# A change to a kernel

A Trainium2 kernel in Tile for eight cores. Each change is traced through the code before it is run; then its result is given, and at the end why.

## The inputs

From the reference program:

~~~python
kernel_name = 'mk_adaln_d2_jaxref_r8_e86b7f'
~~~

The reference program's inputs, by name, type and shape, before any split over the cores:

~~~text
L0_attn_x: bfloat16 [8, 1024, 128]
L0_attn_Wq: bfloat16 [512, 128]
L0_attn_Wk: bfloat16 [512, 128]
L0_attn_Wv: bfloat16 [1024, 128]
L0_ffn_w_q: bfloat16 [128, 2048]
L0_ffn_bn_gamma: bfloat16 [2048]
L0_ffn_bn_beta: bfloat16 [2048]
L0_ffn_keys: bfloat16 [8, 32, 2, 128]
L0_ffn_down_embed: bfloat16 [1024, 128]
L0_ffn_up_embed: bfloat16 [1024, 128]
L0_c: bfloat16 [8, 128]
L0_wmod: bfloat16 [128, 768]
L1_attn_W_qkva: bfloat16 [384, 128]
L1_attn_gamma: bfloat16 [128]
L1_ffn_W_r: bfloat16 [128, 128]
L1_ffn_W_k: bfloat16 [128, 128]
L1_ffn_W_v: bfloat16 [128, 128]
L1_ffn_mu_r: bfloat16 [128]
L1_ffn_mu_k: bfloat16 [128]
L1_c: bfloat16 [8, 128]
L1_wmod: bfloat16 [128, 768]
~~~

## The kernel

This version passes the check below.

~~~python
import concourse.bass as bass
import concourse.tile as tile
from concourse import mybir
from concourse.masks import make_identity
FT = mybir.ActivationFunctionType
OP = mybir.AluOpType
AX = mybir.AxisListType
ET = mybir.EngineType
f32 = mybir.dt.float32
bf16 = mybir.dt.bfloat16
f16 = mybir.dt.float16
i32 = mybir.dt.int32
PSUM = bass.MemoryType.PSUM
ALL = [list(range(8))]
LN_EXP = "natural_log_exp_and_others"
def input_shard_spec():
    core = ("core_a", "core_b", "hbm")
    return {
        "L0_attn_x": (core, None, None),
        "L0_c": (core, None),
        "L1_c": (core, None),
    }
def kernel(tc: tile.TileContext, ins: dict, outs: list) -> None:
    nc = tc.nc
    V, S, G, P = nc.vector, nc.scalar, nc.gpsimd, nc.tensor
    out = outs[0]
    with (
        tc.tile_pool(name="const", bufs=1) as cp,
        tc.tile_pool(name="work", bufs=2) as wp,
        tc.tile_pool(name="psA", bufs=2, space=PSUM) as psA,
        tc.tile_pool(name="psB", bufs=1, space=PSUM) as psB,
        tc.tile_pool(name="psC", bufs=3, space=PSUM) as psC,
    ):
        def T(shape, dt, name, tag=None):
            return cp.tile(shape, dt, name=name, tag=tag or name)
        def W(shape, dt, name, bufs=2):
            return wp.tile(shape, dt, name=name, bufs=bufs)
        def A(shape=(128, 1024), dt=f32):
            return psA.tile(list(shape), dt, name="pA")
        def B(shape=(128, 512), dt=f32):
            return psB.tile(list(shape), dt, name="pB")
        def C(shape=(128, 512), dt=f32):
            return psC.tile(list(shape), dt, name="pC")
        turn = [0]
        def BC(shape=(128, 512), dt=f32):
            turn[0] += 1
            return (B, C)[turn[0] % 2](shape, dt)
        def load(name, shape, src, eng):
            t = T(shape, bf16, name)
            eng.dma_start(out=t[:], in_=src)
            return t
        def flat(ap):
            return ap.rearrange("p a b -> p (a b)")
        def mid(ap, shape):
            return ap.unsqueeze(1).to_broadcast(shape)
        sy, sc_, gp = nc.sync, nc.scalar, nc.gpsimd
        x = load("x", [128, 8, 128], ins["L0_attn_x"][0].rearrange("(c p u) d -> p c u d", p=128, u=2), sy)
        c0 = load("c0", [128, 1], ins["L0_c"].rearrange("a k -> k a"), sc_)
        wm0 = load("wm0", [128, 768], ins["L0_wmod"][:, :], sc_)
        wq = load("wq", [128, 4, 128], ins["L0_attn_Wq"].rearrange("(g p) d -> p g d", p=128), sy)
        wk = load("wk", [128, 4, 128], ins["L0_attn_Wk"].rearrange("(g p) d -> p g d", p=128), sy)
        wv = load("wv", [128, 8, 128], ins["L0_attn_Wv"].rearrange("(g p) d -> p g d", p=128), sc_)
        S.preload_act_table_set(LN_EXP)
        ident = T([128, 128], bf16, "ident")
        make_identity(nc, ident[:])
        fq = load("fq", [128, 2048], ins["L0_ffn_w_q"][:, :], sy)
        dn = load("dn", [128, 8, 128], ins["L0_ffn_down_embed"].rearrange("(c p) d -> p c d", p=128), sy)
        keys = load("keys", [32, 8, 2, 128], ins["L0_ffn_keys"].rearrange("h k s d -> k h s d"), sy)
        gam = load("gam", [128, 16], ins["L0_ffn_bn_gamma"].rearrange("(c p) -> p c", p=128), sy)
        bet = load("bet", [128, 16], ins["L0_ffn_bn_beta"].rearrange("(c p) -> p c", p=128), sy)
        iotx = T([128, 16, 32], i32, "iotx")
        G.iota(iotx[:], pattern=[[0, 16], [1, 32]], base=0, channel_multiplier=0)
        up = T([128, 32, 128], bf16, "up")
        for k in range(4):
            gp.dma_start(out=up[k * 32:(k + 1) * 32], in_=ins["L0_ffn_up_embed"].rearrange("(i j) d -> j i d", j=32))
        c1 = load("c1", [128, 1], ins["L1_c"].rearrange("a k -> k a"), sy)
        wm1 = load("wm1", [128, 768], ins["L1_wmod"][:, :], sy)
        wa = load("wa", [128, 3, 128], ins["L1_attn_W_qkva"].rearrange("(c p) d -> p c d", p=128), sy)
        gm1 = load("gm1", [128, 1], ins["L1_attn_gamma"].rearrange("(p a) -> p a", a=1), sy)
        wst = T([128, 3, 128], bf16, "wst")
        for k, n in enumerate(("L1_ffn_W_r", "L1_ffn_W_k", "L1_ffn_W_v")):
            sy.dma_start(out=wst[:, k, :], in_=ins[n][:, :])
        mur = load("mur", [128, 1], ins["L1_ffn_mu_r"].rearrange("(p a) -> p a", a=1), sy)
        muk = load("muk", [128, 1], ins["L1_ffn_mu_k"].rearrange("(p a) -> p a", a=1), sy)
        eps = T([128, 1], f32, "eps")
        V.memset(eps[:], 1e-5)
        ones = T([128, 1], f32, "ones")
        V.memset(ones[:], 1.0)
        mhalf = T([128, 2], f32, "mhalf")
        V.memset(mhalf[:], -0.5)
        def rsqrt(dst, v, n):
            y, a = W([128, n], f32, "rs_y"), W([128, n], f32, "rs_a")
            V.tensor_scalar(y[:].bitcast(i32), v.bitcast(i32), -0.5, float(0x5F3759DF), OP.mult, OP.add)
            for k in range(2):
                V.tensor_tensor(a[:], y[:], y[:], OP.mult)
                V.scalar_tensor_tensor(a[:], a[:], -0.5, v, OP.mult, OP.mult)
                V.scalar_tensor_tensor(dst if k == 1 else y[:], a[:], 1.5, y[:], OP.add, OP.mult)
        def ln_coef(src, t0, n, on_act=True, E=None):
            st, mv = W([128, n, 6], f32, "ln_st"), W([128, n, 2], f32, "ln_mv")
            rs, nb = W([128, n], f32, "ln_rs"), W([128, n], f32, "ln_nb")
            for t in range(n):
                V.bn_stats(st[:, t, :], src[:, t0 + t, :])
                V.bn_aggr(mv[:, t, :], st[:, t, :])
            if not on_act:
                G.tensor_scalar(rs[:], mv[:, :, 1], 1e-5, None, OP.add)
                G.tensor_tensor(rs[:], rs[:], mhalf[:, 0:n], OP.pow)
                if E is G:
                    G.tensor_tensor(nb[:], mv[:, :, 0], rs[:], OP.mult)
                    G.tensor_scalar(nb[:], nb[:], -1.0, None, OP.mult)
                    return rs, nb
            else:
                S.activation(rs[:], mv[:, :, 1], FT.Ln, bias=eps[:])
                S.activation(rs[:], rs[:], FT.Exp, scale=-0.5)
            V.scalar_tensor_tensor(nb[:], mv[:, :, 0], -1.0, rs[:], OP.mult, OP.mult)
            return rs, nb
        def scale_shift(d, s, rs, nb, on_v):
            if on_v:
                V.tensor_scalar(d, s, rs, nb, OP.mult, OP.add)
            else:
                S.activation(d, s, FT.Identity, bias=nb, scale=rs)
        def normalize(dst, src, t0, n, rs, nb, on_act):
            for t in range(n):
                if on_act(t):
                    S.activation(dst[:, t0 + t, :], src[:, t0 + t, :], FT.Identity, bias=nb[:, t:t + 1], scale=rs[:, t:t + 1])
                else:
                    V.tensor_scalar(dst[:, t0 + t, :], src[:, t0 + t, :], rs[:, t:t + 1], nb[:, t:t + 1], OP.mult, OP.add)
        def vcopy(d, s):
            V.tensor_copy(d, s)
        def scopy(d, s):
            S.copy(d, s)
        def mod_columns(c, wm, name, E):
            cf, sg = W([128, 1], f32, "cf"), W([128, 1], f32, "sg")
            E.tensor_copy(cf[:], c[:])
            S.activation(sg[:], cf[:], FT.Exp, scale=-1.0)
            E.tensor_scalar(sg[:], sg[:], 1.0, None, OP.add)
            V.reciprocal(sg[:], sg[:])
            rep = T([128, 128], bf16, name + "r", "mrep")
            E.tensor_tensor(sg[:], sg[:], cf[:], OP.mult)
            E.tensor_copy(rep[:], sg[:].to_broadcast([128, 128]))
            pc, mc = BC(), T([128, 6], f32, name + "c")
            for k in range(6):
                P.matmul(pc[:, k:k + 1], wm[:, k * 128:(k + 1) * 128], rep[:, 0:1], start=True, stop=True)
            (vcopy if E is V else scopy)(mc[:], pc[:, 0:6])
            E.tensor_scalar(mc[:, 1:5:3], mc[:, 1:5:3], 1.0, None, OP.add)
            clamp(E, mc[:, 2:6:3], 2)
            return rep, mc
        def clamp(E, g, n):
            lo, hi = W([128, 128], f32, "cl_lo"), W([128, 128], f32, "cl_hi")
            E.tensor_scalar(lo[:, :n], g, -0.25, None, OP.min)
            E.tensor_scalar(hi[:, :n], g, 0.25, None, OP.max)
            E.tensor_tensor(hi[:, :n], hi[:, :n], lo[:, :n], OP.subtract)
            E.tensor_scalar(g, g, 0.0, None, OP.is_ge)
            E.tensor_tensor(hi[:, :n], g, hi[:, :n], OP.mult)
            E.tensor_tensor(g, hi[:, :n], lo[:, :n], OP.add)
        def mod_rows(rep, wm, blocks, name):
            pb = BC()
            for i, k in enumerate(blocks):
                P.matmul(pb[:, i * 128:(i + 1) * 128], rep[:], wm[:, k * 128:(k + 1) * 128], start=True, stop=True)
            n = len(blocks)
            mf, mb = T([128, n, 128], f32, name + "f", "mrowf"), T([128, n, 128], bf16, name + "b")
            S.copy(flat(mf[:]), pb[:, 0:n * 128])
            for i, k in enumerate(blocks):
                if k in (1, 4):
                    G.tensor_scalar(mf[:, i, :], mf[:, i, :], 1.0, None, OP.add)
                if k in (2, 5):
                    clamp(G, mf[:, i, :], 128)
            G.tensor_copy(flat(mb[:]), flat(mf[:]))
            return mb
        def fold(mc, k, name):
            L = T([128, 128], bf16, name)
            V.tensor_scalar(L[:], ident[:], mc[:, k:k + 1], None, OP.mult)
            V.tensor_scalar(L[0:1, :], L[0:1, :], mc[0:1, k:k + 1], None, OP.subtract)
            V.tensor_copy(L[:, 0:1], mc[:, k - 1:k])
            return L
        def transpose4(pool, dst, src, t0, n, evac):
            pt = pool((128, 512), src.dtype)
            for t in range(n):
                P.transpose(pt[:, t * 128:(t + 1) * 128], src[:, t0 + t, :], ident[:])
            evac(flat(dst[:, t0:t0 + n, :]), pt[:, 0:n * 128])
        def product(dst, terms, evac):
            pa = BC()
            for o, l, m in terms:
                P.matmul(pa[:, o:o + m.shape[-1]], l, m, start=True, stop=True)
            evac(dst, pa[:])
        rep0, mc0 = mod_columns(c0, wm0, "m0", V)
        xh, h1T = T([128, 8, 128], bf16, "xh"), T([128, 8, 128], bf16, "h1T", "hs")
        wqT, wkT = T([128, 4, 128], bf16, "wqT", "rlu"), T([128, 4, 128], bf16, "wkT", "ka")
        transpose4(C, wqT, wq, 0, 4, scopy)
        transpose4(C, wkT, wk, 0, 4, scopy)
        for t0 in (0, 4):
            rs, nb = ln_coef(x, t0, 4)
            normalize(xh, x, t0, 4, rs, nb, lambda t: t % 2 == 1)
            transpose4(B, h1T, xh, t0, 4, lambda d, s: V.tensor_scalar(d, s, mc0[:, 1:2], mc0[:, 0:1], OP.mult, OP.add))
        V.memset(xh[:, :, 0:1], 1.0)
        h1f = flat(h1T[:])
        QT, KT = T([128, 4, 1024], bf16, "QT"), T([128, 4, 1024], bf16, "KT")
        def project(w, dst, g, q, evac, pool):
            pq = pool()
            P.matmul(pq[:], w[:, g, :], h1f[:, q * 512:(q + 1) * 512], start=True, stop=True)
            evac(dst[:, g, q * 512:(q + 1) * 512], pq[:])
        project(wkT, KT, 0, 0, vcopy, C)
        project(wqT, QT, 0, 0, scopy, C)
        project(wkT, KT, 0, 1, vcopy, C)
        La = fold(mc0, 1, "La")
        dga = T([128, 128], bf16, "dga")
        V.tensor_scalar(dga[:], ident[:], mc0[:, 2:3], None, OP.mult)
        tw = T([128, 8, 128], bf16, "tw", "xn")
        wvx = T([128, 8, 129], bf16, "wvx")
        V.memset(wvx[:, :, 128:129], 0.0)
        V.memset(wvx[0:1, :, 128:129], 1.0)
        def project2(w, dst, g, q):
            product(dst[:, g, q * 512:(q + 1) * 512], [(0, w[:, g, :], h1f[:, q * 512:(q + 1) * 512])], vcopy)
        def value_weights_a(h0):
            product(flat(tw[:, h0:h0 + 4, :]), [(h * 128, wv[:, h0 + h, :], dga[:]) for h in range(4)], vcopy)
        def value_weights_b(h0):
            product(wvx[:, h0:h0 + 4, 0:128], [(0, La[:], flat(tw[:, h0:h0 + 4, :]))], lambda d, p: vcopy(d, p.rearrange("p (a b) -> p a b", a=4)))
        Lt = fold(mc0, 4, "Lt")
        fx, fxT = T([128, 2048], bf16, "fx"), T([128, 16, 128], bf16, "fxT")
        dnT, dnx = T([128, 8, 128], bf16, "dnT", "o1"), T([128, 1024], bf16, "dnx")
        kT = T([128, 16, 32], bf16, "kT")
        def prep_fx(k):
            product(fx[:, k * 512:(k + 1) * 512], [(0, Lt[:], fq[:, k * 512:(k + 1) * 512])], scopy)
        def prep_fxT(k0):
            product(flat(fxT[:, k0:k0 + 4, :]), [(k * 128, fq[:, (k0 + k) * 128:(k0 + k + 1) * 128], Lt[:]) for k in range(4)], scopy)
        def prep_dnx(k):
            product(dnx[:, k * 512:(k + 1) * 512], [(0, Lt[:], flat(dnT[:])[:, k * 512:(k + 1) * 512])], scopy)
        def prep_kT(s):
            pk = BC((128, 512), bf16)
            for h in range(8):
                P.transpose(pk[:, h * 32:(h + 1) * 32], keys[:, h, s, :], ident[0:32, 0:32])
            V.tensor_copy(kT[:, s * 8:(s + 1) * 8, :], pk[:, 0:256].rearrange("p (a b) -> p a b", a=8))
        late = {}
        def prep_gb():
            late["gb"] = mod_rows(rep0, wm0, (5,), "m0")
        def prep_up(k):
            G.tensor_tensor(up[:, k * 4:(k + 1) * 4, :], up[:, k * 4:(k + 1) * 4, :], mid(late["gb"][:, 0, :], [128, 4, 128]), OP.mult)
        def prep_l1_cols():
            late["rep1"], late["mc1"] = mod_columns(c1, wm1, "m1", G)
        def prep_l1_rows():
            late["mb1"] = mod_rows(late["rep1"], wm1, (0, 1, 5), "m1")
        waT, wT = T([128, 3, 128], bf16, "waT"), T([128, 3, 128], bf16, "wT")
        wsc, wvg = T([128, 4, 128], bf16, "wsc"), T([128, 128], bf16, "wvg")
        def prep_wa():
            gs = T([128, 1], f32, "gs")
            G.tensor_scalar(gs[:], gm1[:], float(128 ** 0.5), None, OP.mult)
            transpose4(BC, waT, wa, 0, 3, lambda d, s: S.activation(d, s, FT.Copy, scale=gs[:]))
        def prep_wT():
            transpose4(BC, wT, wst, 0, 3, scopy)
            mus = T([128, 4], f32, "mus")
            G.tensor_copy(mus[:, 0:1], mur[:])
            G.tensor_copy(mus[:, 2:3], muk[:])
            G.tensor_scalar(mus[:, 1:2], mur[:], -1.0, 1.0, OP.mult, OP.add)
            G.tensor_scalar(mus[:, 3:4], muk[:], -1.0, 1.0, OP.mult, OP.add)
            for k in range(4):
                G.tensor_scalar(wsc[:, k, :], wT[:, k // 2, :], mus[:, k:k + 1], None, OP.mult)
            G.tensor_tensor(wvg[:], wT[:, 2, :], late["mb1"][:, 2, :], OP.mult)
            G.tensor_scalar(wvg[:], wvg[:], 0.5, None, OP.mult)
        iot = T([128, 32, 128], f16, "iot")
        def prep_iota(k):
            G.tensor_copy(iot[:, k * 8:(k + 1) * 8, :], iotx[:, 0, k * 8:(k + 1) * 8].unsqueeze(2).to_broadcast([128, 8, 128]))
        x2 = T([128, 8, 128], f32, "x2")
        xh2, xT = T([128, 8, 128], bf16, "xh2"), T([128, 8, 128], bf16, "xT")
        def ln2(c, last):
            rs, nb = ln_coef(x2, 2 * c, 2, last, G)
            if last:
                normalize(xh2, x2, 2 * c, 2, rs, nb, lambda t: t == 1)
            else:
                for t in range(2):
                    G.tensor_scalar(xh2[:, 2 * c + t, :], x2[:, 2 * c + t, :], rs[:, t:t + 1], nb[:, t:t + 1], OP.mult, OP.add)
            (V if last else G).memset(xh2[:, 2 * c:2 * c + 2, 0:1], 1.0)
        rlall = T([128, 64], f32, "rlall")
        def out_proj(ot, c, g, r):
            py = (C if c == 3 and g == 3 and r == 0 else B)()
            for k in range(2):
                P.matmul(py[:, k * 129:k * 129 + 129], ot[:, r, k * 128:(k + 1) * 128], wvx[:, 2 * g + r, :], start=True, stop=True)
            o = ((c * 4 + g) * 2 + r) * 2
            rl = rlall[:, o:o + 2]
            V.reciprocal(rl, py[:, 128:258:129])
            if c == 3 and g >= 2:
                for k in range(2):
                    V.scalar_tensor_tensor(x2[:, 2 * c + k, :], py[:, k * 129:k * 129 + 128], rlall[:, o + k:o + k + 1], x2[:, 2 * c + k, :], OP.mult, OP.add)
                return
            y, ts = W([128, 2, 128], f32, "y", 3), slice(2 * c, 2 * c + 2)
            V.tensor_tensor(y[:], py[:, 0:258].rearrange("p (a b) -> p a b", a=2)[:, :, 0:128], rl.unsqueeze(2).to_broadcast([128, 2, 128]), OP.mult)
            base = x if g == 0 and r == 0 else x2
            add = G.tensor_tensor(x2[:, ts, :], y[:], base[:, ts, :], OP.add)
            added[0] += 1
            if added[0] in pool_fill:
                with tc.issue_after(add.ins):
                    pool_fill[added[0]]()
        def pj(w, d, g, q):
            return lambda: project2(w, d, g, q)
        fill = {1: [pj(wkT, KT, 1, 1), lambda: value_weights_a(0)], 3: [pj(wkT, KT, 2, 0), lambda: value_weights_b(0)],
                5: [pj(wkT, KT, 2, 1), pj(wqT, QT, 3, 0)], 7: [pj(wkT, KT, 3, 0), pj(wkT, KT, 3, 1)],
                9: [lambda: value_weights_a(4), pj(wqT, QT, 0, 1)], 11: [lambda: value_weights_b(4), pj(wqT, QT, 1, 1)],
                13: [pj(wqT, QT, 2, 1), pj(wqT, QT, 3, 1)], 15: [prep_gb]}
        pool_fill = {}
        added = [0]
        for k, m in enumerate((9, 10, 11, 12, 13, 18, 19, 20)):
            pool_fill[m] = lambda k=k: prep_up(k)
        for k, m in enumerate((21, 22, 26, 27)):
            pool_fill[m] = lambda k=k: prep_iota(k)
        mine = T([128, 32], f32, "mine")
        def stats(t0, meanwhile=None):
            pC = C()
            for t in range(8):
                P.matmul(pC[:, 0:128], xh2[:, t, :], xh2[:, t, :], start=t == 0, stop=t == 7)
            Cs = W([128, 128], bf16, "Cs")
            V.tensor_scalar(Cs[:], pC[:, 0:128], 1.0 / 8192, None, OP.mult)
            if meanwhile:
                meanwhile()
            for t in range(t0, 8, 4):
                transpose4(C, xT, xh2, t, 4, scopy)
            for k0 in (0, 8):
                pg = A()
                for k in range(8):
                    P.matmul(pg[:, k * 128:(k + 1) * 128], fx[:, (k0 + k) * 128:(k0 + k + 1) * 128], Cs[:], start=True, stop=True)
                for k in range(8):
                    j = W([128, 128], bf16, "junk")
                    V.scalar_tensor_tensor(j[:], pg[:, k * 128:(k + 1) * 128], 1.0, fxT[:, k0 + k, :], OP.mult, OP.mult,
                                           accum_out=mine[:, 16 + k0 + k:17 + k0 + k])
                V.tensor_copy(mine[:, k0:k0 + 8], pg[:].rearrange("p (a b) -> p a b", a=8)[:, :, 0])
        def true_max_attention():
            with tc.For_i(0, 8) as t:
                for g in range(4):
                    qs = W([128, 128], bf16, "qs")
                    V.tensor_copy(qs[:], QT[:, g, bass.ds(t * 128, 128)])
                    for r in range(2):
                        h = slice(r * 64, r * 64 + 64)
                        ps, m = A(), W([128, 1], f32, "rowmax")
                        for k in range(2):
                            P.matmul(ps[:, k * 512:(k + 1) * 512], qs[h], KT[h, g, k * 512:(k + 1) * 512], start=True, stop=True)
                        V.tensor_reduce(m[:], ps[:], AX.X, OP.max)
                        V.tensor_scalar(m[:], m[:], -1.0, None, OP.mult)
                        pe, pT = W([128, 8, 128], bf16, "gt", 3), W([128, 8, 128], bf16, "gt", 3)
                        S.activation(flat(pe[:]), ps[:], FT.Exp, bias=m[:])
                        pt = C((128, 1024), bf16)
                        for k in range(8):
                            P.transpose(pt[:, k * 128:(k + 1) * 128], pe[:, k, :], ident[:])
                        V.tensor_copy(flat(pT[:]), pt[:])
                        acc, ot = C(), W([128, 2, 256], bf16, "ot", 3)
                        for k in range(8):
                            P.matmul(acc[:, 0:128], xh[:, k, :], pT[:, k, :], start=k == 0, stop=k == 7)
                        V.tensor_copy(ot[:, 0, 0:128], acc[:, 0:128])
                        py, rl = B(), W([128, 1], f32, "rl1")
                        P.matmul(py[:, 0:129], ot[:, 0, 0:128], wvx[:, 2 * g + r, :], start=True, stop=True)
                        V.reciprocal(rl[:], py[:, 128:129])
                        base = x if g == 0 and r == 0 else x2
                        now = bass.ds(t, 1)
                        V.scalar_tensor_tensor(x2[:, now, :], py[:, 0:128].unsqueeze(1), rl[:], base[:, now, :], OP.mult, OP.add)
        units = [(c, g, j) for c in range(4) for g in range(4) for j in range(4)]
        scs = {}
        def scores(n):
            c, g, j = units[n]
            sc = A((128, 2, 2, 256))
            for k in range(2):
                for r in range(2):
                    h, o = slice(r * 64, r * 64 + 64), (2 * j + k) * 128
                    P.matmul(sc[:, r, k, :], KT[h, g, o:o + 128], QT[h, g, c * 256:(c + 1) * 256], start=True, stop=True)
            scs[n] = sc
        proj = []
        with tc.manual_schedule(engines={ET.PE}):
            project(wkT, KT, 1, 0, vcopy, C)
            project(wqT, QT, 1, 0, scopy, C)
            project(wqT, QT, 2, 0, vcopy, C)
            scores(0)
            scores(1)
            for n, (c, g, j) in enumerate(units):
                if j == 0:
                    acc = [C() for _ in range(2)]
                pe = W([128, 2, 2, 256], bf16, "gt", 3)
                S.activation(pe[:].rearrange("p a b c -> p (a b c)"), scs.pop(n)[:].rearrange("p a b c -> p (a b c)"), FT.Exp)
                if n + 2 < len(units):
                    scores(n + 2)
                if j in (0, 2) and proj:
                    for f in proj.pop(0):
                        f()
                for f in fill.pop(n, ()):
                    f()
                for k in range(2):
                    for h in range(2):
                        hs_ = slice(h * 64, h * 64 + 64)
                        P.matmul(acc[h][:].rearrange("p (a b) -> p a b", a=2), xh[hs_, 2 * j + k, :], pe[hs_, :, k, :],
                                 start=j == 0 and k == 0, stop=j == 3 and k == 1)
                if j == 3:
                    ot = W([128, 2, 256], bf16, "ot", 3)
                    o0 = W([128, 512], f32, "two")
                    V.tensor_copy(o0[:], acc[0][:])
                    V.tensor_tensor(flat(ot[:]), o0[:], acc[1][:], OP.add)
                    if n == 3:
                        proj.append([])
                    proj += [[lambda ot=ot, c=c, g=g, r=r: out_proj(ot, c, g, r)] for r in range(2)]
                    if g == 3 and c < 3:
                        proj[-1].append(lambda c=c: ln2(c, False))
                    if g == 1 and c > 1:
                        proj[-2].append(lambda c=c: transpose4(C, xT, xh2, 2 * c - 4, 2, vcopy))
            for p in proj:
                for f in p:
                    f()
            ln2(3, True)
            for k in range(4):
                prep_fx(k)
            for k in range(2):
                prep_fxT(4 * k)
            in_range, safe = W([128, 64], f32, "in_range"), T([128, 1], f32, "safe")
            V.tensor_scalar(in_range[:], rlall[:], 1e-30, None, OP.is_ge)
            V.scalar_tensor_tensor(in_range[:], rlall[:], 1e20, in_range[:], OP.is_le, OP.mult, accum_out=safe[:])
            pn = B()
            P.matmul(pn[0:1, 0:1], safe[:], ones[:], start=True, stop=True)
            redo = T([1, 1], i32, "redo")
            V.tensor_scalar(redo[:], pn[0:1, 0:1], 8191.5, None, OP.is_lt)
            stats(4, lambda: [prep_fxT(4 * k) for k in (2, 3)])
        with tc.If(nc.values_load(redo[0:1, 0:1], min_val=0, max_val=1) > 0):
            true_max_attention()
            for c in range(4):
                ln2(c, True)
            stats(0)
        for t in (0, 4):
            transpose4(BC, dnT, dn, t, 4, scopy)
        for k in range(2):
            prep_kT(k)
        for k in range(2):
            prep_dnx(k)
        every = T([128, 8, 32], f32, "every")
        with tc.collective(replica_groups=ALL, shared_outs=[every[:]], sems=1) as cc:
            (recv,) = cc.sems
            inc = cc.remote_dma_broadcast_einops(every[:], mine[:], remote_sem=recv, repeat="R p f -> S p R f")
            cc.wait_inc(recv, inc, acquire=[every[:]])
        xq = xT[:].rearrange("p t (q s) -> p q t s", q=4)
        ga = T([128, 8, 32, 32], bf16, "ga")
        def gelu(i0):
            pa = A()
            for i in range(4):
                for q in range(4):
                    P.matmul(pa[q * 32:(q + 1) * 32, i * 256:(i + 1) * 256], dnx[:, (i0 + i) * 32:(i0 + i + 1) * 32], xq[:, q],
                             start=True, stop=True, tile_position=(0, q * 32))
            return S.activation(ga[:, :, i0:i0 + 4, :].rearrange("p t i s -> p i t s"), pa[:].rearrange("p (i t s) -> p i t s", i=4, t=8), FT.Gelu_apprx_tanh)
        tot = T([128, 32], f32, "tot")
        V.tensor_reduce(tot[:], every[:].rearrange("p r f -> p f r"), AX.X, OP.add)
        var = T([128, 16], f32, "var")
        V.tensor_tensor(var[:], tot[:, 0:16], tot[:, 0:16], OP.mult)
        V.tensor_tensor(var[:], tot[:, 16:32], var[:], OP.subtract)
        V.tensor_scalar(var[:], var[:], 0.0, None, OP.max)
        sc16, bi16 = T([128, 16], f32, "sc16"), T([128, 16], f32, "bi16")
        V.tensor_scalar(var[:], var[:], 1e-5, None, OP.add)
        rsqrt(sc16[:], var[:], 16)
        V.tensor_tensor(sc16[:], sc16[:], gam[:], OP.mult)
        k2 = T([128, 16, 32], bf16, "k2")
        V.tensor_tensor(k2[:], kT[:], sc16[:].unsqueeze(2).to_broadcast([128, 16, 32]), OP.mult)
        V.tensor_tensor(bi16[:], tot[:, 0:16], sc16[:], OP.mult)
        zb = T([128, 16, 128], bf16, "zb")
        G.memset(zb[:], 0.0)
        V.tensor_tensor(zb[:, :, 0], bet[:], bi16[:], OP.subtract)
        pwe = C()
        for k in range(16):
            P.matmul(pwe[:, k * 32:(k + 1) * 32], fxT[:, k, :], k2[:, k, :], start=True, stop=False)
            pw = P.matmul(pwe[:, k * 32:(k + 1) * 32], zb[:, k, :], kT[:, k, :], start=False, stop=True)
        we = T([128, 512], bf16, "we")
        V.tensor_copy(we[:], pwe[:])
        for k in range(4):
            gelu(4 * k)
        sims = {}
        def sim(t):
            sims[t] = C()
            mm = P.matmul(sims[t][:], xT[:, t, :], we[:], start=True, stop=True)
            if t >= 2:
                e = T([128, 512], f32, "sim%d" % t, {2: "x", 3: "xn", 4: "wvx", 5: "wv", 6: "dn"}.get(t))
                S.copy(e[:], sims[t][:])
                sims[t] = e
            return mm
        sim(0)
        with tc.issue_after(sim(1).ins):
            for k in range(4, 8):
                last = gelu(4 * k)
            for t in range(2, 8):
                sim(t)
        x3 = T([128, 8, 128], f32, "x3")
        identh = T([128, 128], f16, "identh")
        V.tensor_copy(identh[:], ident[:])
        sel, RO = {}, {}
        def select(c):
            X8, Y8 = W([128, 16, 8], f32, "X8"), W([128, 16, 8], f32, "Y8")
            for u in range(2):
                psim = sims.pop(2 * c + u)
                sx = W([128, 16, 32], i32, "sx")
                V.scalar_tensor_tensor(sx[:], psim[:].bitcast(i32).rearrange("p (a b) -> p a b", a=16), -32, iotx[:], OP.bitwise_and, OP.bitwise_or)
                for h in range(8):
                    V.max(X8[:, u * 8 + h, :], sx[:, h, :].bitcast(f32))
                for h in range(8):
                    V.max(Y8[:, u * 8 + h, :], sx[:, 8 + h, :].bitcast(f32))
            xi, yi = W([128, 16, 8], i32, "xi"), W([128, 16, 8], i32, "yi")
            V.tensor_scalar(xi[:], X8[:].bitcast(i32), 31, 5, OP.bitwise_and, OP.logical_shift_left)
            V.tensor_scalar(yi[:], Y8[:].bitcast(i32), 31, None, OP.bitwise_and)
            cand, cidx = W([128, 16, 20], f32, "cand"), W([128, 16, 20], i32, "cidx")
            for E, o, a, b, op in ((V, cand, X8, Y8, OP.add), (G, cidx, xi, yi, OP.add)):
                E.tensor_tensor(o[:, :, 0:8], a[:, :, 0:1].to_broadcast([128, 16, 8]), b[:], op)
                E.tensor_tensor(o[:, :, 8:12], a[:, :, 1:2].to_broadcast([128, 16, 4]), b[:, :, 0:4], op)
                E.tensor_tensor(o[:, :, 12:16].rearrange("p h (a b) -> p h a b", a=2), a[:, :, 2:4].unsqueeze(3).to_broadcast([128, 16, 2, 2]),
                                b[:, :, 0:2].unsqueeze(2).to_broadcast([128, 16, 2, 2]), op)
                E.tensor_tensor(o[:, :, 16:20], a[:, :, 4:8], b[:, :, 0:1].to_broadcast([128, 16, 4]), op)
            V.scalar_tensor_tensor(cand[:].bitcast(i32), cand[:].bitcast(i32), -1024, cidx[:], OP.bitwise_and, OP.bitwise_or)
            best = W([128, 16, 8], f32, "best")
            for h in range(16):
                V.max(best[:, h, :], cand[:, h, :])
            d8, z = W([128, 16, 8], f32, "d8"), W([128, 16], f32, "z")
            V.tensor_tensor(d8[:], best[:], best[:, :, 0:1].to_broadcast([128, 16, 8]), OP.subtract)
            if c == 0:
                with tc.issue_after(last.ins):
                    pre = S.preload_act_table_set("exp_and_others")
                with tc.issue_after(pre.ins):
                    S.activation(d8[:], d8[:], FT.Exp)
            else:
                S.activation(d8[:], d8[:], FT.Exp)
            V.tensor_reduce(z[:], d8[:], AX.X, OP.add)
            V.reciprocal(z[:], z[:])
            pack = W([128, 3, 128], f16, "pack")
            V.tensor_tensor(pack[:, 0, :].rearrange("p (h k) -> p h k", k=8), d8[:], z[:].unsqueeze(2).to_broadcast([128, 16, 8]), OP.mult)
            ib = W([128, 2, 128], i32, "ib")
            bi = flat(best[:]).bitcast(i32)
            V.tensor_scalar(ib[:, 0, :], bi, 5, 31, OP.logical_shift_right, OP.bitwise_and)
            V.tensor_scalar(ib[:, 1, :], bi, 31, None, OP.bitwise_and)
            G.tensor_copy(pack[:, 1:3, :], ib[:])
            ppk = C((128, 512), f16)
            for k in range(3):
                P.transpose(ppk[:, k * 128:(k + 1) * 128], pack[:, k, :], identh[:])
            pkT = W([128, 3, 128], f16, "pkT")
            S.copy(flat(pkT[:]), ppk[:, 0:384])
            sel[c] = pkT
        def build(c):
            pkT = sel.pop(c)
            O = T([128, 32, 128], f16, "O%d" % c, ("QT", "KT")[c % 2])
            sh = [128, 32, 128]
            V.tensor_tensor(O[:], iot[:], mid(pkT[:, 1, :], sh), OP.is_equal)
            R2 = W([128, 32, 128], f16, "R2", 2)
            for k in range(0, 32, 8):
                R = W([128, 8, 128], f16, "R")
                V.tensor_tensor(R[:], iot[:, k:k + 8, :], mid(pkT[:, 2, :], [128, 8, 128]), OP.is_equal)
                V.tensor_tensor(R2[:, k:k + 8, :], R[:], mid(pkT[:, 0, :], [128, 8, 128]), OP.mult)
            RO[c] = (R2, O)
        def tokens(c):
            R, O = RO.pop(c)
            pgs = [A((128, 32, 32)) for _ in range(2)]
            for s_ in range(32):
                for q in range(4):
                    for u in range(2):
                        tk = q * 32 + s_
                        P.matmul(pgs[u][q * 32:(q + 1) * 32, s_, :], R[u * 64:(u + 1) * 64, :, tk], O[u * 64:(u + 1) * 64, :, tk],
                                 start=True, stop=True, tile_position=(u * 64, q * 32))
            return pgs
        def mix(c, pgs):
            py = B()
            for u in range(2):
                t = 2 * c + u
                gt, m = W([128, 32, 32], bf16, "gt", 3), W([128, 32, 32], bf16, "m")
                S.copy(gt[:], pgs[u][:].rearrange("p s i -> p i s"))
                V.tensor_tensor(m[:], gt[:], ga[:, t], OP.mult)
                for i in range(32):
                    for q in range(4):
                        P.matmul(py[q * 32:(q + 1) * 32, u * 128:(u + 1) * 128], m[q * 32:(q + 1) * 32, i, :], up[q * 32:(q + 1) * 32, i, :],
                                 start=i == 0, stop=i == 31, tile_position=(q * 32, q * 32))
            V.tensor_tensor(flat(x3[:, 2 * c:2 * c + 2, :]), py[:, 0:256], flat(x2[:, 2 * c:2 * c + 2, :]), OP.add)
        x4 = T([128, 8, 128], f32, "x4", "fq")
        xh4, xnT = T([128, 8, 128], bf16, "xh4", "xh2b"), T([128, 4, 128, 2], bf16, "xnT")
        ys, o1 = T([128, 4, 256], f32, "ys", "fx"), T([128, 4, 128, 2], bf16, "o1")
        hs = T([128, 1025], bf16, "hs")
        V.memset(hs[:, 0:1], 0.0)
        ob = T([128, 8, 128], bf16, "ob", "xh")
        def layer1(c):
            t0, fast = 2 * c, c == 3
            rs, nb = ln_coef(x3, t0, 2, False)
            xh3, h3 = W([128, 2, 128], f16, "xh3"), W([128, 2, 128], f16, "h3")
            for t in range(2):
                scale_shift(xh3[:, t, :], x3[:, t0 + t, :], rs[:, t:t + 1], nb[:, t:t + 1], fast and t == 0)
            V.tensor_tensor(h3[:], xh3[:], mid(mb1[:, 1, :], [128, 2, 128]), OP.mult)
            V.tensor_tensor(h3[:], h3[:], mid(mb1[:, 0, :], [128, 2, 128]), OP.add)
            nn, sq = W([128, 2], f32, "nn"), W([128, 2, 128], f16, "sq")
            for t in range(2):
                if fast:
                    V.scalar_tensor_tensor(sq[:, t, :], h3[:, t, :], 1.0, h3[:, t, :], OP.mult, OP.mult, accum_out=nn[:, t:t + 1])
                else:
                    S.activation(sq[:, t, :], h3[:, t, :], FT.Square, accum_out=nn[:, t:t + 1])
            V.tensor_scalar(nn[:], nn[:], 1e-24, None, OP.max)
            G.tensor_tensor(nn[:], nn[:], mhalf[:], OP.pow)
            xn = W([128, 2, 128], bf16, "xnb")
            for t in range(2):
                V.tensor_scalar(xn[:, t, :], h3[:, t, :], nn[:, t:t + 1], None, OP.mult)
            pt = C((128, 512), bf16)
            for t in range(2):
                P.transpose(pt[:, t * 128:(t + 1) * 128], xn[:, t, :], ident[:])
            S.copy(xnT[:, c].rearrange("p a u -> p u a"), pt[:, 0:256].rearrange("p (u a) -> p u a", u=2))
            xc = flat(xnT[:, c])
            pa, pq = C(), C()
            P.matmul(pa[:, 0:256], waT[:, 2, :], xc, start=True, stop=True)
            P.matmul(pa[:, 256:512], waT[:, 1, :], xc, start=True, stop=True)
            P.matmul(pq[:, 0:256], waT[:, 0, :], xc, start=True, stop=True)
            sa = W([128, 256], f32, "sa")
            S.activation(sa[:], pa[:, 0:256], FT.Tanh, scale=0.5)
            V.tensor_scalar(sa[:], sa[:], 0.5, 0.5, OP.mult, OP.add)
            V.tensor_tensor_scan(ys[:, c, :], sa[:], pa[:, 256:512], 0.0 if c == 0 else ys[:, c - 1, 255:256], OP.mult, OP.add)
            V.scalar_tensor_tensor(flat(o1[:, c]), pq[:, 0:256], mc1[:, 2:3], ys[:, c, :], OP.mult, OP.mult)
            pt = C((128, 512), bf16)
            for t in range(2):
                P.transpose(pt[:, t * 128:(t + 1) * 128], o1[:, c, :, t], ident[:])
            V.tensor_tensor(flat(x4[:, t0:t0 + 2, :]), pt[:, 0:256], flat(x3[:, t0:t0 + 2, :]), OP.add)
            rs, nb = ln_coef(x4, t0, 2, False)
            for t in range(2):
                scale_shift(xh4[:, t0 + t, :], x4[:, t0 + t, :], rs[:, t:t + 1], nb[:, t:t + 1], fast and t == 0)
            pt = C((128, 512), bf16)
            for t in range(2):
                P.transpose(pt[:, t * 128:(t + 1) * 128], xh4[:, t0 + t, :], ident[:])
            o = 1 + c * 256
            S.activation(hs[:, o:o + 256].rearrange("p (a u) -> p u a", u=2), pt[:, 0:256].rearrange("p (u a) -> p u a", u=2), FT.Identity,
                         bias=mc1[:, 3:4], scale=mc1[:, 4:5])
            now, prev = hs[:, o:o + 256], hs[:, o - 1:o + 255]
            pk, prv = C(), C()
            P.matmul(pk[:, 0:256], wsc[:, 2, :], now, start=True, stop=False)
            P.matmul(pk[:, 0:256], wsc[:, 3, :], prev, start=False, stop=True)
            rl, ka = W([128, 256], bf16, "relu"), W([128, 128, 2], bf16, "ka2")
            S.activation(rl[:], pk[:, 0:256], FT.Relu)
            V.tensor_tensor(flat(ka[:]), rl[:], rl[:], OP.mult)
            for t in range(2):
                r = pk[:, 256 + t * 128:384 + t * 128]
                P.matmul(r, now.rearrange("p (a u) -> p a u", u=2)[:, :, t], wsc[:, 0, :], start=True, stop=False)
                P.matmul(r, prev.rearrange("p (a u) -> p a u", u=2)[:, :, t], wsc[:, 1, :], start=False, stop=True)
            for t in range(2):
                P.matmul(prv[:, t * 128:(t + 1) * 128], ka[:, :, t], wvg[:], start=True, stop=True)
            sr = W([128, 256], f32, "sr")
            S.activation(sr[:], pk[:, 256:512], FT.Tanh, scale=0.5)
            V.scalar_tensor_tensor(sr[:], sr[:], 1.0, prv[:, 0:256], OP.add, OP.mult)
            oc = flat(ob[:, t0:t0 + 2, :])
            V.tensor_tensor(oc, sr[:], flat(x4[:, t0:t0 + 2, :]), OP.add)
            allo = T([128, 8, 256], bf16, "allo%d" % c, ("fxT", "zb", "keys", "allo3")[c])
            with tc.collective(replica_groups=ALL, shared_outs=[allo[:]], sems=1) as cc:
                (rcv,) = cc.sems
                inc = cc.remote_dma_broadcast_einops(allo[:], oc, remote_sem=rcv, repeat="R p f -> S p R f")
                cc.wait_inc(rcv, inc, acquire=[allo[:]])
            dst = out.rearrange("r (c p u) d -> c p r (u d)", p=128, u=2)[c]
            sy.dma_start(out=dst[:, 0:4], in_=allo[:, 0:4, :])
            sc_.dma_start(out=dst[:, 4:8], in_=allo[:, 4:8, :])
        pg = {}
        select(0)
        build(0)
        pg[0] = tokens(0)
        prep_l1_cols()
        prep_l1_rows()
        prep_wa()
        prep_wT()
        mc1, mb1 = late["mc1"], late["mb1"]
        select(1)
        build(1)
        mix(0, pg.pop(0))
        pg[1] = tokens(1)
        select(2)
        layer1(0)
        mix(1, pg.pop(1))
        build(2)
        pg[2] = tokens(2)
        select(3)
        layer1(1)
        mix(2, pg.pop(2))
        build(3)
        pg[3] = tokens(3)
        layer1(2)
        mix(3, pg.pop(3))
        layer1(3)
~~~

## The check

Each version is built for the chip and then run in the instruction-level simulator with its race detector on. The run must end, and the outputs must be finite and agree with the reference within bounds. A version can fail by a data race, a semaphore race, a deadlock, NaN or inf, wrong values, a read of memory that it has not written, or a refusal by the build. The simulator fills memory that was never written with NaN and refuses most reads of bytes that still belong to an earlier tile. Tile gives a tile its slot at its first write; tiles of one tag take their slots in the order in which the code first writes them, while other ready work may be reordered; a deadlock over slots is found when the kernel is built.

## Change 1, to the kernel above

~~~diff
--- before.py
+++ after.py
@@ -457,7 +457,7 @@
             pw = P.matmul(pwe[:, k * 32:(k + 1) * 32], zb[:, k, :], kT[:, k, :], start=False, stop=True)
         we = T([128, 512], bf16, "we")
         V.tensor_copy(we[:], pwe[:])
-        for k in range(4):
+        for k in range(2):
             gelu(4 * k)
         sims = {}
         def sim(t):
@@ -468,11 +468,14 @@
                 S.copy(e[:], sims[t][:])
                 sims[t] = e
             return mm
+        with tc.issue_after(pw.ins):
+            gelu(8)
+            gelu(12)
         sim(0)
         with tc.issue_after(sim(1).ins):
             for k in range(4, 8):
                 last = gelu(4 * k)
-            for t in range(2, 8):
+            for t in range(2, 4):
                 sim(t)
         x3 = T([128, 8, 128], f32, "x3")
         identh = T([128, 128], f16, "identh")
@@ -535,18 +538,34 @@
             for k in range(0, 32, 8):
                 R = W([128, 8, 128], f16, "R")
                 V.tensor_tensor(R[:], iot[:, k:k + 8, :], mid(pkT[:, 2, :], [128, 8, 128]), OP.is_equal)
-                V.tensor_tensor(R2[:, k:k + 8, :], R[:], mid(pkT[:, 0, :], [128, 8, 128]), OP.mult)
+                E = G if c in (1, 2) and k < 16 else V
+                E.tensor_tensor(R2[:, k:k + 8, :], R[:], mid(pkT[:, 0, :], [128, 8, 128]), OP.mult)
             RO[c] = (R2, O)
         def tokens(c):
             R, O = RO.pop(c)
             pgs = [A((128, 32, 32)) for _ in range(2)]
-            for s_ in range(32):
-                for q in range(4):
-                    for u in range(2):
+            for u in range(2):
+                for s_ in range(32):
+                    for q in range(4):
                         tk = q * 32 + s_
                         P.matmul(pgs[u][q * 32:(q + 1) * 32, s_, :], R[u * 64:(u + 1) * 64, :, tk], O[u * 64:(u + 1) * 64, :, tk],
                                  start=True, stop=True, tile_position=(u * 64, q * 32))
             return pgs
+        def mix_last(pgs):
+            m = W([128, 32, 2, 32], bf16, "ml", 1)
+            for u in range(2):
+                V.tensor_tensor(m[:, :, u, :], pgs[u][:].rearrange("p s i -> p i s"), ga[:, 6 + u], OP.mult)
+            ya = [A((128, 2, 512)) for _ in range(2)]
+            for i in range(32):
+                for q in range(4):
+                    P.matmul(ya[q // 2][:, q % 2, 0:64], up[q * 32:(q + 1) * 32, i, :], m[q * 32:(q + 1) * 32, i].rearrange("p u s -> p (u s)"),
+                             start=i == 0, stop=i == 31, tile_position=(q * 32, 0))
+            yT, pt = W([128, 2, 4, 32], bf16, "yT", 1), C((128, 512), bf16)
+            for k, cp_ in enumerate((vcopy, scopy)):
+                cp_(yT[:, :, 2 * k:2 * k + 2, :].rearrange("p u q s -> p q u s"), ya[k][:, :, 0:64].rearrange("p q (u s) -> p q u s", u=2))
+            for u in range(2):
+                P.transpose(pt[:, u * 128:(u + 1) * 128], yT[:, u].rearrange("p q s -> p (q s)"), ident[:])
+            V.tensor_tensor(flat(x3[:, 6:8, :]), pt[:, 0:256], flat(x2[:, 6:8, :]), OP.add)
         def mix(c, pgs):
             py = B()
             for u in range(2):
@@ -571,8 +590,9 @@
             xh3, h3 = W([128, 2, 128], f16, "xh3"), W([128, 2, 128], f16, "h3")
             for t in range(2):
                 scale_shift(xh3[:, t, :], x3[:, t0 + t, :], rs[:, t:t + 1], nb[:, t:t + 1], fast and t == 0)
-            V.tensor_tensor(h3[:], xh3[:], mid(mb1[:, 1, :], [128, 2, 128]), OP.mult)
-            V.tensor_tensor(h3[:], h3[:], mid(mb1[:, 0, :], [128, 2, 128]), OP.add)
+            E = G if c < 2 else V
+            E.tensor_tensor(h3[:], xh3[:], mid(mb1[:, 1, :], [128, 2, 128]), OP.mult)
+            E.tensor_tensor(h3[:], h3[:], mid(mb1[:, 0, :], [128, 2, 128]), OP.add)
             nn, sq = W([128, 2], f32, "nn"), W([128, 2, 128], f16, "sq")
             for t in range(2):
                 if fast:
@@ -641,6 +661,8 @@
         select(0)
         build(0)
         pg[0] = tokens(0)
+        for t in range(4, 8):
+            sim(t)
         prep_l1_cols()
         prep_l1_rows()
         prep_wa()
@@ -661,5 +683,5 @@
         build(3)
         pg[3] = tokens(3)
         layer1(2)
-        mix(3, pg.pop(3))
+        mix_last(pg.pop(3))
         layer1(3)
~~~

### Trace

1. The hunks, in diff order.
- `for k in range(2)`: only `gelu(0)` and `gelu(4)` stay in this loop. Pool tag pA, 2 slots of 2 banks.
- `issue_after(pw.ins)` around `gelu(8)` and `gelu(12)`; the later sim loop shrinks to t = 2, 3.
- `build`: for c = 1, 2 and k = 0, 8 the R2 product goes to GpSimd. Tags R, R2, pkT.
- `tokens`: u becomes the outer loop over `pgs[u]`.
- `mix_last`: new work tiles `ml` [128,32,2,32] bf16 and `yT` [128,2,4,32] bf16, bufs 1 each; two pA tiles; one pC tile.
- `layer1`: the h3 multiply and add go to GpSimd for c = 0, 1.
- `sim(4..7)` move after `tokens(0)`; tags wvx, wv, dn, sim7.
- `mix(3, ...)` becomes `mix_last(...)`.

2. Gelu order. pA first writes were gelu 0, 4, 8, 12, then 16 to 28, and remain so. `pw` holds the k = 15 second matmul, so it exists before the `with`. The edge makes the PE matmuls of `gelu(8)` follow `pw`. Does `pw` need anything from `gelu(8)`? It reads zb and kT and writes `pwe` in pC. No cycle. `last` is still `gelu(28)`'s activation, which `select(0)` uses. Closed.

3. Moved sims. `sims.pop(2 * c + u)` takes 0, 1 in `select(0)`; 2, 3 in `select(1)`; 4, 5 in `select(2)`; 6, 7 in `select(3)`. `sim(4..7)` stands before `select(1)`, so every key exists. In pC, sims 0 and 1 hold two slots until `select(0)` reads them; sims 2 and 3 pass through the third, then `ppk`, then sims 4 to 7, each emptied by `S.copy`. Do their operands survive? `xT` and `we` have private tags with one tile each. The tags wvx, wv and dn have had their earlier readers already (out_proj, value_weights_a, the dnT transposes). No later tile in those tags is written. Closed.

4. `build` on GpSimd. R is f16 SBUF, pkT is f16 SBUF and R2 is SBUF; the Trainium skill's PSUM page bars GpSimd from PSUM, and none of these is there. For c = 1: k = 0, 8 go to G and k = 16, 24 to V, writing disjoint ranges `R2[:, k:k + 8, :]`. Tag R has two slots; the V compare at k = 16 must wait for G's read at k = 0, a cross-engine dependency that Tile tracks. No cycle, since G depends only on earlier V compares. Closed.

5. `tokens`. For u = 0, s_ = 0..31, q = 0..3 fill `pgs[0]`; then u = 1 fills `pgs[1]`. Row tile u = 0 writes only the two banks of `pgs[0]`, row tile 64 only those of `pgs[1]`. Every matmul is start and stop, with K = 64 in one instruction, so clearing written-bits harms no sum. Slots are first written pgs[0], pgs[1], as before. Closed.

6. `mix_last`, producers. `m[:, :, u, :]` is [128,32,32], the PSUM input is `pgs[u]` as p i s, and `ga[:, 6 + u]` is p i s in SBUF: one PSUM tensor input, a legal VectorE form. Both u halves are written before i = 0 reads `m[..., i]`, 64 contiguous elements.

7. `mix_last`, matmuls. lhsT is `up[q*32:(q+1)*32, i, :]`, K = 32 and M = 128; rhs has N = 64; output is 128 partitions. Can two row tiles collide in a bank? q = 0 uses ya[0] bank 0, q = 1 ya[0] bank 1, q = 2 ya[1] bank 0, q = 3 ya[1] bank 1: four different banks. Each bank has one group, start at i = 0, stop at i = 31, so no foreign clear occurs. Slots: both pA slots hold pgs; ya[0]'s first write (i = 0, q = 0) waits for the V product of u = 0, and ya[1]'s (i = 0, q = 2) for that of u = 1. Both products precede every matmul through `m` anyway. No deadlock.

8. Values. ya[q//2][d, q%2, u*32+s] = sum over i, j of up[q*32+j, i, d] * m[q*32+j, i, u, s]. The old `mix` put the same sum at partition q*32+s. The copies write yT[d, u, q, s] for q = 0, 1 (V) and 2, 3 (S), covering all four. The transpose gives pt[q*32+s, d], bf16 in and bf16 out, and x3 receives it plus x2. One bf16 rounding, of `yT`, is added, and that of `gt` is dropped. Values hold.

9. `layer1` on GpSimd: xh3, h3 and mb1 are SBUF. `mb1` is bound before `layer1(0)` runs. Closed.

10. Space. The new tags are `ml`, 32*2*32*2 = 4096 bytes, and `yT`, 512 bytes. Tag `m` keeps its two slots since `mix(0..2)` still use it; nothing else is dropped. The kernel has large tiles, so the total is formed, each tag rounded to 32 bytes.

11. Const pool, bytes per partition.
- x 2048, wm0 1536, wq+wk+wv 4096, ident 256, fq 4096, dn 2048, keys 4096, iotx 2048, up 8192: 28416.
- wm1 1536, wa 768, wst 768, mrep 256, mrowf 1536, m0b+m1b 1024, xh 2048, hs 2080, rlu+ka 2048, QT+KT 16384: 28448.
- La+dga+Lt 768, xn 2048, wvx 2080, fx 4096, fxT 4096, o1 2048, dnx 2048, kT 1024, waT+wT 1536, wsc 1024, wvg 256, iot 8192: 29216.
- x2 4096, xh2+xT 4096, rlall 256, mine 128, every 1024, ga 16384, tot/var/sc16/bi16 320, k2 1024, zb 4096, we 1024, sim7 2048, x3 4096, identh 256, xh2b 2048, xnT 2048, allo3 4096: 47040.
- Sixteen tiny tiles (c0, c1, gam, bet, gm1, mur, muk, eps, ones, mhalf, m0c, m1c, gs, mus, safe, redo): 512.
- Sum 133632.

12. Work pool, size times bufs.
- rs 256, ln 384, cf+sg 128, cl 2048, y 3072, Cs+junk+qs 1536, rowmax+rl1 128, gt 6144, ot 3072, two 4096, in_range 512: 21376.
- X8+Y8 2048, sx 4096, xi+yi 2048, cand+cidx 5120, best+d8+z 2176, pack 1536, ib 2048, pkT 1536, R2 16384, R 4096, m 4096: 45184.
- xh3+h3+sq 3072, nn 64, xnb 1024, sa 2048, relu+ka2 2048, sr 2048: 10304.
- Old sum 76864; with 4608 added, 81472.

13. Totals: before, 133632 + 76864 = 210496. After, 215104. The Trainium skill's SBUF page gives 224 KiB active minus 16 KiB descriptor scratch on trn2, about 208 KiB = 212992. The old total fits by 2496 bytes, which agrees with the passing kernel; the new one exceeds it by 2112. Could the sum be high by that much? Charging single-use tags one slot (rs_y, rs_a, in_range) returns only 384 bytes. Both pools are open together, so nothing overlaps. The suspicion stands.

14. Weighing. Dataflow, banks, slots and engines close in every hunk; the riskiest new access, four row tiles accumulating at once, closes on `ya[q // 2][:, q % 2, 0:64]`. The only fault is space: `ml` and `yT` push SBUF past its limit by about 2 KiB, and that is met at build on every schedule. The remaining doubt is the exact usable limit. The forecast is a build refusal for lack of SBUF.

Verdict before the run: the build refuses it (chance of passing: 30 in 100).

### Result

The version was refused by the build.

~~~text
ValueError: Not enough space for pool "work" with 79.5625 kb per partition, max_allocated=0 in MemoryType.SB. There was 77.34375 kb per partition left
Pool allocated at kernel.py:34
~~~

## Trying a fix

Step 13 found it: its 81472 bytes are the message's 79.5625 kb for pool "work", against 77.34375 kb left, 2272 bytes too many. Moving `ml` into tag R2 drops 4096 bytes; `build(2)`'s slot there is idle after `tokens(2)`.

~~~diff
--- before.py
+++ after.py
@@ -553,5 +553,5 @@
             return pgs
         def mix_last(pgs):
-            m = W([128, 32, 2, 32], bf16, "ml", 1)
+            m = W([128, 32, 2, 32], bf16, "R2", 2)
             for u in range(2):
                 V.tensor_tensor(m[:, :, u, :], pgs[u][:].rearrange("p s i -> p i s"), ga[:, 6 + u], OP.mult)
~~~

The work pool falls to 77376 bytes, 75.5625 kb, which leaves 1824 bytes spare. The tile needs 4096 of a slot's 8192 bytes. It is the fifth tile of R2, so it waits for the reads of `tokens(2)`, which never wait for it. A second fault could still show in `mix_last` or in the moved sims, but their banks, slots and sums close in the trace. Chance of passing: 86 in 100.

The patched version passed the check.

The 81472 bytes quoted above are step 12's sum, not step 13's, which adds it to the const sum. The run confirms that the pools fit and that `mix_last` gives accepted values with `m` in tag R2; it tests no hunk alone, and the patched version was not run on a chip. The patch cures the fault for the check and keeps every part of the change. It gives up only a private slot: `m` now waits for the reads of `tokens(2)`. Tag `iot`, 8192 bytes and last read in `build(3)`, is by the code another place, untried here.

## Why change 1 failed

The build's message gives the rule that decides: a pool must fit in what the pools opened before it leave. By the code, without `offset=` each tag takes its largest tile times its bufs, and tags do not share slots, so the idle slots of R2 were of no help to a tile with a tag of its own. Before the change the work pool came to 76864 bytes, 2336 under the remainder; `ml` and `yT` added 4608.

On a chip. The build refuses this version, so no program exists and nothing reaches a chip.

The trace in hindsight. The forecast was right, through steps 10 to 13: the work sum is exact. Step 13's "exceeds it by 2112" is false: 81472 − 79200 = 2272. Its "fits by 2496 bytes" is likewise 79200 − 76864 = 2336. Both are off by 160 bytes, either in the const sum or in the 212992 limit; the message does not say which. Step 4's "G depends only on earlier V compares" is false: the product also reads `pkT[:, 0, :]`, written by `S.copy(flat(pkT[:]), ppk[:, 0:384])`; the finding is unaffected. The doubt in step 14 is settled as far as the work pool goes. The patched version passed with the dataflow hunks in place together, so no second fault showed in the check.

To carry over. When a change adds a work tile to a nearly full SBUF, sum every tag as padded size times its bufs and compare it with what the other pools leave; a few KiB decides it.
